# A change to a kernel

A Trainium2 kernel in raw Bass. Each change is traced through the code before it is run; then its result is given, and at the end why.

## The inputs

From the reference program:

~~~python
kernel_name = 'mk_early_fusion_d1_tok_img768_r4_2d7279'
~~~

The reference program's inputs, by name, type and shape:

~~~text
x: float32 [32, 3, 224, 224]
txt: float32 [32, 77, 192]
L0_tok_W: float32 [192, 768]
L0_tok_b: float32 [192]
L0_ffn_fc1_w: float32 [768, 192]
L0_ffn_fc1_b: float32 [768]
L0_ffn_fc2_w: float32 [192, 768]
L0_ffn_fc2_b: float32 [192]
L0_ffn_gate_pair: float32 [6, 2, 192]
L0_ffn_atom_in_w: float32 [5, 768, 192]
L0_ffn_atom_in_b: float32 [5, 768]
L0_ffn_atom_out_w: float32 [5, 192, 768]
L0_ffn_atom_out_b: float32 [5, 192]
L0_ffn_balance_bias: float32 [6, 2]
~~~

## The kernel

This version passes the check below. Parts that the changes do not touch are left out, as marked.

~~~python
from contextlib import ExitStack
import concourse.bass as bass
import concourse.mybir as mybir
ALU = mybir.AluOpType
ACT = mybir.ActivationFunctionType
AX = mybir.AxisListType
F32 = mybir.dt.float32
F16 = mybir.dt.float16
U32 = mybir.dt.uint32
ABSMAX = bass.bass_isa.ReduceOp.absmax
NB = 32
D = 192
NI = 196
S = 273
PD = 768
KP = PD // 128
HID = 768
KH = HID // 128
NCLS, NATOM = 6, 5
EPS = 1e-5
MB = NI - 128
MC = S - 256
GC = 7
PC = GC * MC
NC = -(-NB // GC)
PCL = (NB - (NC - 1) * GC) * MC
ONE, HI, HI2, LO2, LO1, VW = 1, 2, 194, 258, 322, 450
FLO2, FLO1, FW = 192, 256, 384
SCALE = D ** -0.5
SHIFT = 15 * 0.6931471805599453 - D ** 0.5
MASKED = -30000.0
TOP = 2.0 ** 14
COLS_A, COLS_B = S, S - 128
PCOL_B, PCOL_C, PCOLS = COLS_A, COLS_A + COLS_B, COLS_A + COLS_B + MC
N_STEP = NB * 2 // 4
PAIRS = [(0, 3), (0, 4), (1, 3), (1, 4), (2, 3), (2, 4)]
def atom_tokens(a):
    return (2 * a, 1, 2, 0) if a < 3 else (a - 3, 2, 3, 1)
def valid(n, last):
    return not isinstance(n, int) or 0 <= n < last
def after(n, least):
    return not isinstance(n, int) or n >= least
def build(nc, x, wtok, btok, txtb, txtc, fc1, b1, fc2, b2, gatew, gateb, ain1, ain2, abin,
          aout, about1, about2, out_ab, out_c, out_cls):
    split_c = nc.dram_tensor("split_c", [NC * PC, VW], F16).ap()
    attn_c = nc.dram_tensor("attn_c", [NC * PC, D], F32).ap()
    ctx = ExitStack()
    with ctx:
        def sb(name, shape, dt, within=ctx):
            return within.enter_context(nc.sbuf_tensor(name, shape, dt))
        def sem(name):
            return ctx.enter_context(nc.semaphore(name))
        bank = [ctx.enter_context(nc.psum_tensor(f"bank{b}", [128, 512], F32)) for b in range(8)]
# ... lines 54 to 56 left out
        ident = sb("ident", [128, 128], F16)
        ident32 = sb("ident32", [128, 128], F32)
        w1hi = sb("w1hi", [128, 2, HID], F16)
        w1lo = sb("w1lo", [128, 2, HID], F16)
        w2hi = sb("w2hi", [128, KH, D], F16)
        w2lo = sb("w2lo", [128, KH, D], F16)
        b1_sb = sb("b1_sb", [128, KH], F32)
        peak = sb("peak", [128, 3], F32)
# ... lines 65 to 71 left out
        x2 = sb("x2", [128, 2, 4, D], F32)
        v2 = sb("v2", [128, 2, 4, FW], F16)
        xt2 = sb("xt2", [128, 2, 3, 512], F16)
        st2 = sb("st2", [128, 4, 6], F32)
        mv2 = sb("mv2", [128, 4, 2], F32)
# ... lines 77 to 82 left out
        btok_sb = sb("btok_sb", [128, D], F32, actx)
        never = sb("never", [128, 128], F16, actx)
        v = sb("v", [128, 4, 2, VW], F16, actx)
        vcall = sb("vcall", [MC, NB, VW], F16, actx)
        vc = sb("vc", [MC, 2, VW], F16, actx)
        xt = sb("xt", [128, 2, 4, S + 1], F16, actx)
        ct = sb("ct", [128, 4, NC * PC], F16, actx)
        x32 = sb("x32", [128, 2, 2, D], F32, actx)
        p32 = sb("p32", [128, 2, PCOLS], F32, actx)
        phi = sb("phi", [128, 2, PCOLS], F16, actx)
        plo = sb("plo", [128, 2, PCOLS], F16, actx)
        xc32 = sb("xc32", [PC, NC, D], F32, actx)
        vcp = sb("vcp", [PC, NC, VW], F16, actx)
        ac = sb("ac", [MC, 2, D], F32, actx)
        st = sb("st", [128, 2, 6], F32, actx)
        mv = sb("mv", [128, 2, 2], F32, actx)
        ve = sb("ve", [128, 2], F32, actx)
        rstd = sb("rstd", [128, 2], F32, actx)
        stc = sb("stc", [PC, NC, 6], F32, actx)
        mvc = sb("mvc", [PC, NC, 2], F32, actx)
        vec = sb("vec", [PC, NC], F32, actx)
        rstdc = sb("rstdc", [PC, NC], F32, actx)
        rden = sb("rden", [128, 3], F32, actx)
        w1st = sb("w1st", [128, 2, HID], F32, actx)
# ... lines 107 to 109 left out
        g32 = sb("g32", [128, 3, 512], F32, bctx)
        ghi = sb("ghi", [128, 2, KH, 512], F16, bctx)
        glo = sb("glo", [128, 2, KH, 512], F16, bctx)
        acp = sb("acp", [PC, NC, D], F32, bctx)
        ain1_sb = sb("ain1_sb", [128, NATOM, HID], F32, bctx)
        ain2_sb = sb("ain2_sb", [64, NATOM, HID], F32, bctx)
# ... lines 116 to 118 left out
        about2_sb = sb("about2_sb", [64, NATOM], F32, bctx)
        hcls = sb("hcls", [96, 2, D], F32, bctx)
        xcls = sb("xcls", [96, 2, D], F32, bctx)
        gw_sb = sb("gw_sb", [96, 2, 2, D], F32, bctx)
        gb_sb = sb("gb_sb", [96, 2, 2], F32, bctx)
        scr = sb("scr", [96, D], F32, bctx)
        dots = sb("dots", [96, 2, 5], F32, bctx)
        sq = sb("sq", [96, 2, 3], F32, bctx)
        rn = sb("rn", [96, 2, 3], F32, bctx)
        lg = sb("lg", [96, 2, 8], F32, bctx)
        stk = sb("stk", [96, 2, 6], F32, bctx)
        mvk = sb("mvk", [96, 2, 2], F32, bctx)
        xct1 = sb("xct1", [128, NCLS, NB], F32, bctx)
        xct2 = sb("xct2", [64, NCLS, NB], F32, bctx)
        gt = sb("gt", [128, KH, 2, NCLS, NB], F32, bctx)
        cand1 = sb("cand1", [128, 2, NCLS, NB], F32, bctx)
        cand2 = sb("cand2", [64, 2, NCLS, NB], F32, bctx)
        ps_tok = [bank[0], bank[1]]
        ps_t = bank[2][:, :].bitcast(F16).rearrange("p (a k n) -> p a k n", a=2, k=4)
        ps_s = bank[3]
        ps_o, ps_oc = bank[4], bank[5]
        ps_t2 = [bank[b][:, :].bitcast(F16)[:, 0:768].rearrange("p (a k n) -> p a k n", a=2, k=3) for b in (2, 0)]
        ps_f1 = [bank[1], bank[6], bank[7]]
        ps_f2 = [bank[4], bank[5]]
        ps_ct = bank[3]
        ld_w = sem("ld_w")
        ld_x = [sem(f"ld_x{b}") for b in range(4)]
        ld_txtc = sem("ld_txtc")
        ld_txtb = [sem(f"ld_txtb{b}") for b in range(4)]
        ld_ffn = sem("ld_ffn")
        ld_split = sem("ld_split")
        st_split = sem("st_split")
        st_ac = [sem(f"st_ac{b}") for b in range(2)]
        ld_acp = sem("ld_acp")
        ld_atom = sem("ld_atom")
        ld_hcls = sem("ld_hcls")
        st_out = sem("st_out")
# ... lines 156 to 164 left out
        c_turned = sem("c_turned")
        c_kept = sem("c_kept")
        w_peak = sem("w_peak")
        w_peaks = sem("w_peaks")
# ... lines 169 to 171 left out
        tokb_done = sem("tokb_done")
        ha_ready = sem("ha_ready")
        hb_ready = sem("hb_ready")
        stat_done = sem("stat_done")
        mv_ready = sem("mv_ready")
# ... lines 177 to 180 left out
        vlo_ready = sem("vlo_ready")
        t_done = sem("t_done")
        xt_ready = sem("xt_ready")
        xtc_ready = sem("xtc_ready")
        vc_ready = sem("vc_ready")
        qk_done = sem("qk_done")
        p_exp = sem("p_exp")
        p_lo = sem("p_lo")
# ... lines 189 to 223 left out
        k_out = sem("k_out")
        def slots(eng, slot, between=None):
            for i in range(-2, 2):
                slot(0, i)
                if between and i == 0:
                    between()
            with eng.Fori(0, (NB - 4) // 4) as t:
                for c in range(2, 6):
                    slot(t, c)
            for i in range(NB - 2, NB):
                slot(0, i)
        last_step = N_STEP + 2
        def steps(eng, step, between=None):
            for s in range(-2, 2):
                step(0, s)
                if between and s == 1:
                    between()
            with eng.Fori(0, (N_STEP - 4) // 2) as t:
                for c in range(2, 4):
                    step(t, c)
            for s in range(N_STEP - 2, last_step + 1):
                step(0, s)
        def tiles(s):
            if isinstance(s, int) and s >= N_STEP:
                return (4, PC) if s == N_STEP else (1, PCL)
            return 4, 128
        def rows(s, k):
            if isinstance(s, int) and s >= N_STEP:
                return hc[0:tiles(s)[1], 4 * (s - N_STEP) + k, :]
            return h[:, s * 4 + k, :]
        def rows_all(s):
            n, m = tiles(s)
            if isinstance(s, int) and s >= N_STEP:
                return hc[0:m, 4 * (s - N_STEP):4 * (s - N_STEP) + n, :]
            return h[:, bass.ds(s * 4, 4), :]
        def tiles_before(s):
            return s * 4 if not isinstance(s, int) or s <= N_STEP + 1 else 4 * (N_STEP + 1) + 1
        def pairs_before(s):
            return s * 2 if not isinstance(s, int) or s <= N_STEP + 1 else 2 * (N_STEP + 1) + 1
        block = ctx.enter_context(nc.Block())
        @block.sync
        def _(eng):
# ... lines 266 to 272 left out
            eng.wait_ge(c_split, 2)
            eng.dma_start(split_c.rearrange("(c p) d -> p c d", p=PC), vcp[:, :, :]).then_inc(st_split, 16)
            eng.dma_start(x_sb[:, 2], x[2]).then_inc(ld_x[2], 16)
            eng.dma_start(x_sb[:, 3], x[3]).then_inc(ld_x[3], 16)
# ... lines 277 to 282 left out
            eng.dma_start(b2_sb[:, :], b2).then_inc(ld_ffn, 16)
            def slot(t, c):
                i = t * 4 + c
                if valid(i, NB) and valid(i + 6, NB) or isinstance(i, int) and -2 <= i < 0:
                    eng.wait_ge(tokb_done, i + 3)
                    eng.dma_start(x_sb[:, (c + 2) % 4], x[i + 6]).then_inc(ld_x[(c + 2) % 4], 16)
                if valid(i, NB):
                    eng.wait_ge(attn_added, 3 * (i + 1))
                    eng.dma_start(attn_c[bass.ds(i * MC, MC), :], ac[:, c % 2, :]).then_inc(st_ac[c % 2], 16)
                    if valid(i + 4, NB):
                        eng.dma_start(hs[MB:128, c % 4, 1, :], txtb[i + 4]).then_inc(ld_txtb[c % 4], 16)
            for i in range(-2, 2):
                slot(0, i)
            with eng.Fori(0, 6) as t:
                for c in range(2, 6):
                    slot(t, c)
            for i in range(26, NB):
                slot(0, i)
            for b in range(2):
                eng.wait_ge(st_ac[b], 16 * NB // 2)
            eng.dma_start(acp[:, 0:NC - 1, :],
                          attn_c[0:(NC - 1) * PC, :].rearrange("(c p) d -> p c d", p=PC)).then_inc(ld_acp, 16)
            eng.dma_start(acp[0:PCL, NC - 1, :], attn_c[(NC - 1) * PC:NB * MC, :]).then_inc(ld_acp, 16)
            for n in range(NCLS):
                eng.dma_start(hcls[32 * (n % 3):32 * (n % 3) + 32, n // 3, :],
                              h[n:n + 1, 0:2 * NB:2, :]).then_inc(ld_hcls, 16)
            eng.dma_start(gw_sb[:, :, :, :], gatew).then_inc(ld_hcls, 16)
            eng.dma_start(gb_sb[:, :, :], gateb).then_inc(ld_hcls, 16)
            for dst, src in ((ain1_sb[:, :, :], ain1), (ain2_sb[:, :, :], ain2), (abin_sb[:, :, :], abin),
                             (aout_sb[:, :, :, :], aout), (about1_sb[:, :], about1), (about2_sb[:, :], about2)):
                eng.dma_start(dst, src).then_inc(ld_atom, 16)
            def step(t, c):
                s = t * 2 + c
                if valid(s - 1, last_step):
                    n, m = tiles(s - 1)
                    eng.wait_ge(y_ready, tiles_before(s - 1) + n)
                    if isinstance(s, int) and s - 1 >= N_STEP:
                        g = 4 * (s - 1 - N_STEP)
                        dst = out_c[0:m, g:g + n, :]
                    else:
                        dst = out_ab[s - 1]
                    eng.dma_start(dst, rows_all(s - 1)).then_inc(st_out, 16)
            def class_out():
                eng.wait_ge(k_out, 4)
                eng.dma_start(out_cls, hcls[:, :, :]).then_inc(st_out, 16)
# ... lines 328 to 330 left out
        def _(eng):
            def tokens(t, c, half):
                n, b, m = t * 4 + c, c % 4, (128, MB)[half]
                if not valid(n, NB):
                    return
                if half == 0:
                    if isinstance(n, int) and n == 0:
                        eng.wait_ge(ld_w, 32)
                    eng.wait_ge(ld_x[b], (t + (c // 4 + 1)) * 16)
                if after(n, 1):
                    eng.wait_ge((ha_ready, hb_ready)[half], n)
                for k in range(KP):
                    mm = eng.matmul(ps_tok[half][0:m, 0:D], x_sb[:, b, k, 128 * half:128 * half + m],
                                    wtok_sb[:, k, :], start=(k == 0), stop=(k == KP - 1))
                mm.then_inc((toka_done, tokb_done)[half], 1)
            def turn(t, c):
                n, b = t * 4 + c, c % 4
                if not valid(n, NB):
                    return
                eng.wait_ge(vhi_ready, 2 * (n + 1))
                eng.wait_ge(vlo_ready, 2 * (n + 1))
                if after(n, 1):
                    eng.wait_ge(xt_ready, n)
                for a in range(2):
                    for k, src in enumerate(split_columns(v[:, b, a, :])):
                        mm = eng.transpose(ps_t[:, a, k, :], src, ident[:, :])
                mm.then_inc(t_done, 1)
            def split_columns(r):
                return r[:, HI:HI + 128], r[:, LO1:LO1 + 128], r[:, HI2:HI2 + 128], r[:, HI + 128:HI2 + 64]
            def product(out, b, t0, t1, s0, s1):
                X = xt[:, b]
                eng.matmul(out, X[:, 0, t0:t1], X[:, 0, s0:s1], start=True, stop=False)
                eng.matmul(out, X[:, 0, t0:t1], X[:, 1, s0:s1], start=False, stop=False)
                eng.matmul(out, X[:, 1, t0:t1], X[:, 0, s0:s1], start=False, stop=False)
                eng.matmul(out, X[:, 3, t0:t1], X[:, 2, s0:s1], start=False, stop=False)
                eng.matmul(out, X[64:128, 2, t0:t1], X[64:128, 3, s0:s1], start=False, stop=False)
            def scores(t, c):
                n, b = t * 4 + c, c % 2
                if not valid(n, NB):
                    return
                eng.wait_ge(xt_ready, n + 1)
                eng.wait_ge(xtc_ready, n + 1)
                if isinstance(n, int) and n == 0:
                    eng.wait_ge(masks_ready, 3)
                if after(n, 1):
                    eng.wait_ge(p_exp, 4 * n)
                for t0, t1, col, width in ((0, 128, 0, COLS_A), (128, 256, PCOL_B, COLS_B), (256, S, PCOL_C, MC)):
                    m = t1 - t0
                    product(ps_s[0:m, col:col + width], b, t0, t1, t0, S)
                    mm = eng.matmul(ps_s[0:m, col:col + m], ident[0:m, 0:m], never[0:m, 0:m],
                                    start=False, stop=True)
                mm.then_inc(qk_done, 1)
            def values(t, c):
                n, b, pb = t * 4 + c, c % 4, c % 2
                if not valid(n, NB):
                    return
                eng.wait_ge(p_exp, 4 * (n + 1))
                eng.wait_ge(p_lo, 2 * (n + 1))
                eng.wait_ge(vc_ready, n + 1)
                if after(n, 1):
                    eng.wait_ge(attn_added, 3 * n)
                blocks = ((128, 0), (128, PCOL_B - 128), (MC, PCOL_C - 256))
                for q, (s0, s1, out) in enumerate(((0, 128, ps_o[:, 0:D + 1]), (128, 256, ps_o[:, D + 1:2 * D + 2]),
                                                   (256, S, ps_oc[0:MC, 0:D + 1]))):
                    for r in range(q + 1):
                        m, col = blocks[r]
                        row = vc[:, pb, :] if r == 2 else v[:, b, r, :]
                        hi, lo = phi[0:m, pb, col + s0:col + s1], plo[0:m, pb, col + s0:col + s1]
                        eng.matmul(out, hi, row[:, ONE:HI2], start=(r == 0), stop=False)
                        eng.matmul(out, lo, row[:, ONE:HI2], start=False, stop=False)
                        eng.matmul(out[:, 129:D + 1], hi, row[:, LO2:LO1], start=False, stop=False)
                        mm = eng.matmul(out[:, 1:129], hi, row[:, LO1:VW], start=False, stop=(r == q))
                mm.then_inc(pv_done, 1)
            def turn_c():
                eng.wait_ge(masks_ready, 3)
                eng.wait_ge(c_split, 2)
                for g in range(NC):
                    if g:
                        eng.wait_ge(c_kept, g)
                    for k, src in enumerate(split_columns(vcp[:, g, :])):
                        mm = eng.transpose(ps_t[:, 0, k, 0:PC], src, ident[0:PC, 0:PC])
                    mm.then_inc(c_turned, 1)
                eng.wait_ge(c_kept, NC)
            def slot(t, c):
                tokens(t, c + 2, 0)
                turn(t, c + 1)
                if isinstance(t, int) and c == -2:
                    turn_c()
                tokens(t, c + 2, 1)
                scores(t, c + 1)
                values(t, c)
            slots(eng, slot)
            def turn2(t, c):
                s, b = t * 2 + c, c % 2
                if not valid(s, last_step):
                    return
                n, m = tiles(s)
                eng.wait_ge(v2hi_ready, s + 1)
                eng.wait_ge(v2lo_ready, 2 * (s + 1))
                if isinstance(s, int) and s == 0:
                    eng.wait_ge(attn_added, 3 * NB)
                if after(s, 1):
                    eng.wait_ge(xt2_ready, pairs_before(s))
                for k in range(n):
                    for j, src in enumerate((v2[0:m, b, k, 0:128], v2[0:m, b, k, FLO1:FW], v2[0:m, b, k, 128:FLO1])):
                        mm = eng.transpose(ps_t2[k // 2][:, k % 2, j, 0:m], src, ident[0:m, 0:m])
                    if k % 2 or k == n - 1:
                        mm.then_inc(t2_done, 1)
            def fc1_products(t, c):
                s, b = t * 2 + c, c % 2
                if not valid(s, last_step):
                    return
                n, m = tiles(s)
                N = n * m
# ... lines 445 to 447 left out
                X = xt2[:, b]
                for q in range(KH):
                    if after(s, 1) or q >= 3:
                        eng.wait_ge(gelu_done, s * KH + (q - 2))
                    out = ps_f1[q % 3][:, 0:N]
# ... lines 453 to 459 left out
            def fc2_products(t, c):
                s, b = t * 2 + c, c % 2
                if not valid(s, last_step):
                    return
                n, m = tiles(s)
                eng.wait_ge(ghi_ready, KH * (s + 1))
                eng.wait_ge(glo_ready, KH * (s + 1))
                if after(s, 1):
                    eng.wait_ge(y_ready, tiles_before(s))
                for k in range(n):
                    out = ps_f2[k // 2][0:m, D * (k % 2):D * (k % 2) + D]
                    for q in range(KH):
                        hi, lo = ghi[:, b, q, m * k:m * k + m], glo[:, b, q, m * k:m * k + m]
                        eng.matmul(out, hi, w2hi[:, q, :], start=(q == 0), stop=False)
                        eng.matmul(out, hi, w2lo[:, q, :], start=False, stop=False)
                        mm = eng.matmul(out, lo, w2hi[:, q, :], start=False, stop=(q == KH - 1))
                    if k % 2 or k == n - 1:
                        mm.then_inc(f2_done, 1)
            def step(t, c):
                turn2(t, c + 1)
                fc1_products(t, c)
                fc2_products(t, c - 1)
            def class_tokens():
                eng.wait_ge(k_xcls, 2)
                for j in range(2):
                    w = slice(96 * j, 96 * j + 96)
                    eng.transpose(ps_ct[:, w], xcls[:, j, 0:128], ident32[0:96, 0:96])
                    mm = eng.transpose(ps_ct[0:64, 192 + 96 * j:288 + 96 * j], xcls[:, j, 128:D],
                                       ident32[0:96, 0:96])
                mm.then_inc(k_turned, 1)
                eng.wait_ge(k_xct, 2)
                eng.wait_ge(ld_atom, 16 * 6)
                eng.wait_ge(gelu_done, 2 * KH)
                for a in range(NATOM):
                    n0, dn, n, _ = atom_tokens(a)
                    for q in range(KH):
# ... lines 496 to 500 left out
                        eng.matmul(out, ain1_sb[:, a, w], xct1[:, n0:n0 + dn * (n - 1) + 1:dn, :],
                                   start=True, stop=False)
                        mm = eng.matmul(out, ain2_sb[:, a, w], xct2[:, n0:n0 + dn * (n - 1) + 1:dn, :],
                                        start=False, stop=True)
                        if q % 3 == 2:
                            mm.then_inc(k_hid, 1)
                eng.wait_ge(k_gelu, NATOM * KH)
                for a in range(NATOM):
                    n0, dn, n, r = atom_tokens(a)
                    for half, (m, out) in enumerate(((128, ps_f1[0]), (64, ps_f1[1]))):
                        out = out[0:m, 0:384].rearrange("p (r n b) -> p r n b", r=2, n=NCLS)
                        for q in range(KH):
                            mm = eng.matmul(out[:, 1 - r, n0:n0 + dn * (n - 1) + 1:dn, :],
                                            aout_sb[:, a, q, 128 * half:128 * half + m],
                                            gt[:, q, 1 - r, n0:n0 + dn * (n - 1) + 1:dn, :],
                                            start=(q == 0), stop=(q == KH - 1))
                        mm.then_inc(k_cand, 1)
                eng.wait_ge(k_biased, 2 * NATOM)
                for j in range(2):
                    for r in range(2):
                        out = (ps_f1[2], ps_ct)[j][0:96, D * r:D * r + D]
                        eng.transpose(out[:, 0:128], cand1[:, r, 3 * j:3 * j + 3, :], ident32[:, :])
                        mm = eng.transpose(out[:, 128:D], cand2[:, r, 3 * j:3 * j + 3, :], ident32[0:64, 0:64])
                    mm.then_inc(k_back, 1)
                eng.wait_ge(k_out, 4)
            steps(eng, step, class_tokens)
        @block.scalar
        def _(eng):
            eng.wait_ge(c_norm, NC)
            eng.copy(vcp[:, :, HI:HI2], xc32[:, :, :]).then_inc(c_hi, 1)
            eng.copy(vcp[:, :, HI2:LO2], xc32[:, :, 128:D]).then_inc(c_hi, 1)
            def slot(t, c):
                n, b = t * 4 + (c + 1), (c + 1) % 2
                if valid(n, NB):
                    eng.wait_ge(qk_done, n + 1)
                    if after(n, 2):
                        eng.wait_ge(p_lo, 2 * (n - 1))
                        eng.wait_ge(pv_done, n - 1)
                    for dst in (p32, phi):
                        for m, c0, c1 in ((128, 0, PCOL_C), (MC, PCOL_C, PCOLS)):
                            eng.activation(dst[0:m, b, c0:c1], ps_s[0:m, c0:c1], ACT.Exp, bias=shift[0:m, 0:1],
                                           scale=SCALE).then_inc(p_exp, 1)
                n, b = t * 4 + (c + 2), (c + 2) % 4
                if valid(n, NB):
                    eng.wait_ge(x32_ready, 2 * (n + 1))
                    if after(n, 4):
                        eng.wait_ge(pv_done, n - 3)
                    eng.copy(v[:, b, :, HI:HI2], x32[:, c % 2, :, :]).then_inc(vhi_ready, 1)
                    eng.copy(v[:, b, :, HI2:LO2], x32[:, c % 2, :, 128:D]).then_inc(vhi_ready, 1)
            slots(eng, slot)
            def gelu(t, c, q):
                s = t * 2 + c
                N = tiles(s)[0] * tiles(s)[1]
                eng.wait_ge(f1_done, s * KH + (q + 1))
                if after(s, 1) or q >= 3:
                    eng.wait_ge(glo_ready, s * KH + (q - 2))
                eng.activation(g32[:, q % 3, 0:N], ps_f1[q % 3][:, 0:N], ACT.Gelu, bias=b1_sb[:, q:q + 1],
                               scale=down[:, 0:1]).then_inc(gelu_done, 1)
            def gelu_hi(t, c, q):
                s = t * 2 + c
                N = tiles(s)[0] * tiles(s)[1]
                eng.wait_ge(gelu_done, s * KH + (q + 1))
                if q == 0 and after(s, 2):
                    eng.wait_ge(f2_done, pairs_before(s - 1))
                eng.activation(ghi[:, c % 2, q, 0:N], g32[:, q % 3, 0:N], ACT.Copy,
                               scale=up[:, 3:4]).then_inc(ghi_ready, 1)
            def step(t, c):
                s = t * 2 + c
# ... lines 569 to 575 left out
                if valid(n, last_step):
                    k, m = tiles(n)
                    eng.wait_ge(x2_ready, tiles_before(n) + k)
                    if after(n, 2):
                        eng.wait_ge(t2_done, pairs_before(n - 1))
                    eng.copy(v2[0:m, c % 2, 0:k, 0:D], x2[0:m, c % 2, 0:k, :]).then_inc(v2hi_ready, 1)
            def class_tokens():
                eng.wait_ge(ld_atom, 16 * 6)
                for a in range(NATOM):
                    n0, dn, n, r = atom_tokens(a)
                    for q in range(KH):
                        eng.wait_ge(k_hid, 2 * a + q // 3 + 1)
                        src = ps_f1[(2 * a + q // 3) % 3][:, 96 * (q % 3):96 * (q % 3) + NB * n]
                        eng.activation(gt[:, q, r, n0:n0 + dn * (n - 1) + 1:dn, :],
                                       src.rearrange("p (n b) -> p n b", b=NB), ACT.Gelu,
                                       bias=abin_sb[:, a, q:q + 1]).then_inc(k_gelu, 1)
                eng.wait_ge(k_abs, 2)
                eng.activation(lg[:, :, 3], lg[:, :, 2], ACT.Tanh, scale=0.5).then_inc(k_tanh, 1)
                for a in range(NATOM):
                    n0, dn, n, r = atom_tokens(a)
                    for half, (m, src, dst, bias) in enumerate(((128, ps_f1[0], cand1, about1_sb),
                                                                (64, ps_f1[1], cand2, about2_sb))):
                        eng.wait_ge(k_cand, 2 * NATOM)
                        src = src[0:m, 0:384].rearrange("p (r n b) -> p r n b", r=2, n=NCLS)
                        eng.activation(dst[:, 1 - r, n0:n0 + dn * (n - 1) + 1:dn, :],
                                       src[:, 1 - r, n0:n0 + dn * (n - 1) + 1:dn, :], ACT.Identity,
                                       bias=bias[:, a:a + 1]).then_inc(k_biased, 1)
            steps(eng, step, class_tokens)
        @block.gpsimd
        def _(eng):
            eng.memset(half_neg[:, :], -0.5).then_inc(const_ready, 1)
            eng.memset(eps[:, :], EPS).then_inc(const_ready, 1)
            eng.memset(shift[:, :], SHIFT).then_inc(const_ready, 1)
            eng.memset(ident[:, :], 0.0).then_inc(const_ready, 1)
            eng.memset(ident32[:, :], 0.0).then_inc(const_ready, 1)
            eng.memset(never[:, :], 0.0).then_inc(const_ready, 1)
# ... lines 612 to 615 left out
            eng.wait_ge(const_ready, 10)
            eng.affine_select(out=ident[:, :], in_=ident[:, :], compare_op=ALU.not_equal, fill=1.0,
                              base=0, pattern=[[-1, 128]], channel_multiplier=1).then_inc(masks_ready, 1)
            eng.affine_select(out=ident32[:, :], in_=ident32[:, :], compare_op=ALU.not_equal, fill=1.0,
# ... lines 620 to 622 left out
            eng.wait_ge(c_mv, NC)
            eng.tensor_tensor(vec[:, :], mvc[:, :, 1], eps[0:PC, 0:NC], ALU.add).then_inc(c_ve, 1)
            eng.wait_ge(c_ve, 1)
            eng.tensor_tensor(rstdc[:, :], vec[:, :], half_neg[0:PC, 0:NC], ALU.pow).then_inc(c_rstd, 1)
            eng.wait_ge(c_hi, 2)
            eng.tensor_tensor(vcp[:, :, LO1:VW], xc32[:, :, 0:128], vcp[:, :, HI:HI + 128],
                              ALU.subtract).then_inc(c_split, 1)
            eng.tensor_tensor(vcp[:, :, LO2:LO1], xc32[:, :, 128:D], vcp[:, :, HI2:LO2],
                              ALU.subtract).then_inc(c_split, 1)
            def slot(t, c):
                n, b = t * 4 + (c + 1), (c + 1) % 2
                if valid(n, NB):
                    if isinstance(n, int) and n == 0:
                        eng.wait_ge(c_kept, NC)
                        eng.wait_ge(ld_split, 16)
                    if after(n, 2):
                        eng.wait_ge(qk_done, n - 1)
                    eng.tensor_copy(xt[:, b, :, 256:S], ct[:, :, bass.ds(n * MC, MC)]).then_inc(xtc_ready, 1)
                    if after(n, 2):
                        eng.wait_ge(pv_done, n - 1)
                    eng.tensor_copy(vc[:, b, :], vcall[:, n, :]).then_inc(vc_ready, 1)
                n, b = t * 4 + (c + 2), (c + 2) % 4
                if valid(n, NB):
                    eng.wait_ge(mv_ready, 2 * (n + 1))
                    eng.tensor_tensor(ve[:, :], mv[:, :, 1], eps[:, 0:2], ALU.add).then_inc(ve_ready, 1)
                    eng.wait_ge(ve_ready, n + 1)
                    eng.tensor_tensor(rstd[:, :], ve[:, :], half_neg[:, 0:2], ALU.pow).then_inc(rstd_ready, 1)
                    eng.wait_ge(vhi_ready, 2 * (n + 1))
                    eng.tensor_tensor(v[:, b, :, LO1:VW], x32[:, c % 2, :, 0:128], v[:, b, :, HI:HI + 128],
                                      ALU.subtract).then_inc(vlo_ready, 1)
                    eng.tensor_tensor(v[:, b, :, LO2:LO1], x32[:, c % 2, :, 128:D], v[:, b, :, HI2:LO2],
                                      ALU.subtract).then_inc(vlo_ready, 1)
            def weight_peaks():
                eng.wait_ge(w_peak, 3)
                eng.partition_all_reduce(peaks[:, 0:3], peak[:, :], 128, ABSMAX).then_inc(w_peaks, 1)
            slots(eng, slot, weight_peaks)
            def step(t, c):
                n, b = t * 2 + (c + 2), c % 2
                if not valid(n, last_step):
                    return
                k, m = tiles(n)
# ... lines 664 to 677 left out
            def class_rows():
                eng.wait_ge(k_dve, 4)
                eng.tensor_tensor(lg[:, :, 0], mvk[:, :, 1], eps[0:96, 0:2], ALU.add).then_inc(k_ve, 1)
                eng.wait_ge(k_ve, 1)
                eng.tensor_tensor(lg[:, :, 1], lg[:, :, 0], half_neg[0:96, 0:2], ALU.pow).then_inc(k_rstd, 1)
                eng.wait_ge(k_gates, 1)
                eng.tensor_tensor(rn[:, :, :], sq[:, :, :],
                                  half_neg[0:96, 0:6].rearrange("p (a b) -> p a b", a=2), ALU.pow).then_inc(k_rn, 1)
            steps(eng, step, class_rows)
        @block.vector
        def _(eng):
            eng.wait_ge(ld_txtc, 16)
            for g in range(NC):
                eng.bn_stats(stc[:, g, :], hc[:, g, :]).then_inc(c_stat, 1)
            for g in range(NC):
                eng.wait_ge(c_stat, g + 1)
                eng.bn_aggr(mvc[:, g, :], stc[:, g, :]).then_inc(c_mv, 1)
            eng.wait_ge(c_rstd, 1)
            for g in range(NC):
                eng.tensor_scalar(xc32[:, g, :], hc[:, g, :], mvc[:, g, 0:1], rstdc[:, g:g + 1],
                                  ALU.subtract, ALU.mult).then_inc(c_norm, 1)
            def keep_c():
                for g in range(NC):
                    eng.wait_ge(c_turned, g + 1)
                    eng.tensor_copy(ct[:, :, PC * g:PC * g + PC], ps_t[:, 0, :, 0:PC]).then_inc(c_kept, 1)
            def low_probs(t, c):
                n, b = t * 4 + c, c % 2
                if not valid(n, NB):
                    return
                eng.wait_ge(p_exp, 4 * (n + 1))
                if after(n, 2):
                    eng.wait_ge(pv_done, n - 1)
                for m, c0, c1 in ((128, 0, PCOL_C), (MC, PCOL_C, PCOLS)):
                    eng.tensor_tensor(plo[0:m, b, c0:c1], p32[0:m, b, c0:c1], phi[0:m, b, c0:c1],
                                      ALU.subtract).then_inc(p_lo, 1)
            def add_bias(t, c, half):
                n, b, m = t * 4 + c, c % 4, (128, MB)[half]
                if not valid(n, NB):
                    return
                done, ready = ((toka_done, ha_ready), (tokb_done, hb_ready))[half]
                eng.wait_ge(done, n + 1)
                eng.tensor_tensor(hs[0:m, b, half, :], ps_tok[half][0:m, 0:D], btok_sb[0:m, :],
                                  ALU.add).then_inc(ready, 1)
                if half:
                    eng.wait_ge(ld_txtb[b], (t + (c // 4 + 1)) * 16)
                eng.wait_ge(ready, n + 1)
                eng.bn_stats(st[:, half, :], hs[:, b, half, :]).then_inc(stat_done, 1)
            def aggregate(t, c, half):
                if valid(t * 4 + c, NB):
                    eng.bn_aggr(mv[:, half, :], st[:, half, :]).then_inc(mv_ready, 1)
            def statistics_there(t, c, half):
                n = t * 4 + c
                if valid(n, NB):
                    eng.wait_ge(stat_done, n * 2 + (half + 1))
            def keep_columns(t, c):
                n, b = t * 4 + c, c % 2
                if not valid(n, NB):
                    return
                eng.wait_ge(t_done, n + 1)
                if after(n, 2):
                    eng.wait_ge(qk_done, n - 1)
                eng.tensor_copy(xt[:, b, :, 0:256].rearrange("p k (a n) -> p a k n", a=2),
                                ps_t[:, :, :, :]).then_inc(xt_ready, 1)
            def normalise(t, c):
                n, b = t * 4 + c, c % 2
                if not valid(n, NB):
                    return
                eng.wait_ge(mv_ready, 2 * (n + 1))
                eng.wait_ge(rstd_ready, n + 1)
                if after(n, 2):
                    eng.wait_ge(vlo_ready, 2 * (n - 1))
                for a in range(2):
                    eng.tensor_scalar(x32[:, b, a, :], hs[:, c % 4, a, :], mv[:, a, 0:1], rstd[:, a:a + 1],
                                      ALU.subtract, ALU.mult).then_inc(x32_ready, 1)
            def add_attention(t, c):
                n, b = t * 4 + c, c % 2
                if not valid(n, NB):
                    return
                eng.wait_ge(pv_done, n + 1)
                eng.reciprocal(rden[:, 0:2], ps_o[:, 0:D + 2:D + 1]).then_inc(rden_ready, 1)
                eng.reciprocal(rden[0:MC, 2:3], ps_oc[0:MC, 0:1]).then_inc(rden_ready, 1)
                eng.wait_ge(rden_ready, 2 * (n + 1))
                for a in range(2):
                    eng.scalar_tensor_tensor(h[:, n * 2 + a, :], ps_o[:, (D + 1) * a + 1:(D + 1) * (a + 1)],
                                             rden[:, a:a + 1], hs[:, c % 4, a, :],
                                             ALU.mult, ALU.add).then_inc(attn_added, 1)
                if after(n, 2):
                    eng.wait_ge(st_ac[b], (t * 2 + c // 2) * 16)
                eng.tensor_scalar(ac[:, b, :], ps_oc[0:MC, 1:D + 1], rden[0:MC, 2:3], None,
                                  ALU.mult).then_inc(attn_added, 1)
            def slot(t, c):
                add_bias(t, c + 2, 0)
                if isinstance(t, int) and c == -2:
                    keep_c()
                statistics_there(t, c + 2, 0)
                keep_columns(t, c + 1)
                aggregate(t, c + 2, 0)
                add_bias(t, c + 2, 1)
                statistics_there(t, c + 2, 1)
                low_probs(t, c)
                aggregate(t, c + 2, 1)
                normalise(t, c + 2)
                add_attention(t, c)
            def split_weights():
                eng.wait_ge(ld_ffn, 64)
                eng.tensor_reduce(peak[:, 0:1], w1st[:, :, :], AX.XY, ALU.max, apply_absolute_value=True).then_inc(w_peak, 1)
                eng.tensor_reduce(peak[:, 1:2], b1_sb[:, :], AX.X, ALU.max, apply_absolute_value=True).then_inc(w_peak, 1)
                eng.tensor_reduce(peak[:, 2:3], w2st[:, :, :], AX.XY, ALU.max, apply_absolute_value=True).then_inc(w_peak, 1)
                eng.wait_ge(w_peaks, 1)
                eng.scalar_tensor_tensor(peaks[:, 3:4], peaks[:, 0:1], float(D), peaks[:, 1:2],
                                         ALU.mult, ALU.add).then_inc(w_pow, 1)
                eng.wait_ge(w_pow, 1)
                eng.tensor_scalar(peaks[:, :], peaks[:, :], 2.0 ** -60, None, ALU.max).then_inc(w_pow, 1)
                eng.wait_ge(w_pow, 2)
                eng.tensor_scalar(pow2[:, :].bitcast(U32), peaks[:, :].bitcast(U32), 0x7F800000, None,
                                  ALU.bitwise_and).then_inc(w_pow, 1)
                eng.wait_ge(w_pow, 3)
                eng.tensor_scalar(down[:, :], pow2[:, :], 1 / TOP, None, ALU.mult).then_inc(w_pow, 1)
                eng.wait_ge(w_pow, 4)
                eng.reciprocal(up[:, :], down[:, :]).then_inc(w_pow, 1)
                eng.wait_ge(w_pow, 5)
                eng.tensor_tensor(down[:, 1:2], down[:, 2:3], down[:, 3:4], ALU.mult).then_inc(w_pow, 1)
                eng.wait_ge(w_pow, 6)
                for src, hi, lo, k in ((w1st, w1hi, w1lo, 0), (w2st, w2hi, w2lo, 2)):
                    eng.tensor_scalar(hi[:, :, :], src[:, :, :], up[:, k:k + 1], None, ALU.mult).then_inc(w_split, 1)
                for n, (src, hi, lo, k) in enumerate(((w1st, w1hi, w1lo, 0), (w2st, w2hi, w2lo, 2))):
                    eng.wait_ge(w_split, n + 1)
                    eng.scalar_tensor_tensor(lo[:, :, :], src[:, :, :], up[:, k:k + 1], hi[:, :, :],
                                             ALU.mult, ALU.subtract).then_inc(w_split, 1)
            slots(eng, slot, split_weights)
            eng.wait_ge(attn_added, 3 * NB)
            def statistics(t, c):
                s = t * 2 + c
                if not valid(s, last_step):
                    return
                n, m = tiles(s)
# ... lines 814 to 823 left out
            def aggregate2(t, c):
                s = t * 2 + c
                if not valid(s, last_step):
                    return
                n, m = tiles(s)
                for k in range(n):
                    eng.bn_aggr(mv2[0:m, k, :], st2[0:m, k, :]).then_inc(mv2_ready, 1)
            def normalise2(t, c):
                s, b = t * 2 + c, c % 2
                if not valid(s, last_step):
                    return
                n, m = tiles(s)
                eng.wait_ge(mv2_ready, tiles_before(s) + n)
                eng.wait_ge(rstd2_ready, s + 1)
                if after(s, 2):
                    eng.wait_ge(v2lo_ready, 2 * (s - 1))
                for k in range(n):
                    eng.tensor_scalar(x2[0:m, b, k, :], rows(s, k), mv2[0:m, k, 0:1], rstd2[0:m, k:k + 1],
                                      ALU.subtract, ALU.mult).then_inc(x2_ready, 1)
            def keep_columns2(t, c):
                s, b = t * 2 + c, c % 2
                if not valid(s, last_step):
                    return
                n, m = tiles(s)
                if after(s, 2):
                    eng.wait_ge(f1_done, (s - 1) * KH)
                for j in range((n + 1) // 2):
                    w = min(2, n - 2 * j)
                    eng.wait_ge(t2_done, pairs_before(s) + (j + 1))
                    eng.tensor_copy(xt2[:, b, :, 2 * m * j:2 * m * j + w * m].rearrange("p k (a n) -> p a k n", a=w),
                                    ps_t2[j][:, 0:w, :, 0:m]).then_inc(xt2_ready, 1)
            def low_gelu(t, c, q):
                s = t * 2 + c
                if not valid(s, last_step):
                    return
                N = tiles(s)[0] * tiles(s)[1]
                eng.wait_ge(ghi_ready, s * KH + (q + 1))
                if q == 0 and after(s, 2):
                    eng.wait_ge(f2_done, pairs_before(s - 1))
                eng.scalar_tensor_tensor(glo[:, c % 2, q, 0:N], g32[:, q % 3, 0:N], up[:, 3:4],
                                         ghi[:, c % 2, q, 0:N], ALU.mult, ALU.subtract).then_inc(glo_ready, 1)
            def outputs(t, c):
                s = t * 2 + c
                if not valid(s, last_step):
                    return
                n, m = tiles(s)
                eng.wait_ge(h2b_ready, s + 1)
                for k in range(n):
                    if k % 2 == 0:
                        eng.wait_ge(f2_done, pairs_before(s) + (k // 2 + 1))
                    eng.scalar_tensor_tensor(rows(s, k), ps_f2[k // 2][0:m, D * (k % 2):D * (k % 2) + D],
                                             down[0:m, 1:2], rows(s, k), ALU.mult, ALU.add).then_inc(y_ready, 1)
            def step(t, c):
                statistics(t, c + 2)
                keep_columns2(t, c + 1)
                aggregate2(t, c + 2)
                for q in range(3):
                    low_gelu(t, c, q)
                normalise2(t, c + 2)
                for q in range(3, KH):
                    low_gelu(t, c, q)
                outputs(t, c - 1)
# ... lines 886 to 914 left out
                def linked(ins):
                    link[0] += 1
                    ins.then_inc(k_dve, 1)
                    eng.wait_ge(k_dve, link[0])
# ... lines 919 to 939 left out
_OUT_AB = (N_STEP, 128, 4, D)
_OUT_C = (PC, NC, D)
_OUT_CLS = (96, 2, D)
def kernel(**inputs):
# ... lines 944 to 956 left out
    def per_class(w):
        w = w.reshape(2, 3, 1, *w.shape[1:]).swapaxes(0, 1)
        w = np.broadcast_to(w, (3, 2, NB) + w.shape[3:])
        return w.swapaxes(1, 2).reshape(96, 2, *w.shape[3:])
# ... lines 961 to 981 left out
    for name, val in laid.items():
        val = np.ascontiguousarray(val)
        arrays[f"in_{name}"] = val
        args.append(nc.dram_tensor(f"in_{name}", val.shape, mb.dt.from_np(val.dtype), kind="ExternalInput").ap())
    for name, shape in (("ab", _OUT_AB), ("c", _OUT_C), ("cls", _OUT_CLS)):
        args.append(nc.dram_tensor(f"out_{name}", shape, F32, kind="ExternalOutput").ap())
# ... lines 988 to 996 left out
~~~

## The check

Each version is built for the chip and then run in the instruction-level simulator with its race detector on. The run must end, and the outputs must be finite and agree with the reference within bounds. A version can fail by a data race, a semaphore race, a deadlock, NaN or inf, wrong values, a read of memory that it has not written, or a refusal by the build. The simulator fills memory that was never written with NaN and refuses most reads of bytes that still belong to an earlier tile.

## Change 1, to the kernel above

~~~diff
--- before.py
+++ after.py
@@ -350,7 +350,7 @@
                 eng.wait_ge(vhi_ready, 2 * (n + 1))
                 eng.wait_ge(vlo_ready, 2 * (n + 1))
                 if after(n, 1):
-                    eng.wait_ge(xt_ready, n)
+                    eng.wait_ge(xt_ready, 2 * n)
                 for a in range(2):
                     for k, src in enumerate(split_columns(v[:, b, a, :])):
                         mm = eng.transpose(ps_t[:, a, k, :], src, ident[:, :])
@@ -368,7 +368,7 @@
                 n, b = t * 4 + c, c % 2
                 if not valid(n, NB):
                     return
-                eng.wait_ge(xt_ready, n + 1)
+                eng.wait_ge(xt_ready, 2 * (n + 1))
                 eng.wait_ge(xtc_ready, n + 1)
                 if isinstance(n, int) and n == 0:
                     eng.wait_ge(masks_ready, 3)
@@ -413,12 +413,12 @@
                 eng.wait_ge(c_kept, NC)
             def slot(t, c):
                 tokens(t, c + 2, 0)
+                tokens(t, c + 2, 1)
                 turn(t, c + 1)
                 if isinstance(t, int) and c == -2:
                     turn_c()
-                tokens(t, c + 2, 1)
+                values(t, c)
                 scores(t, c + 1)
-                values(t, c)
             slots(eng, slot)
             def turn2(t, c):
                 s, b = t * 2 + c, c % 2
@@ -529,8 +529,16 @@
             eng.wait_ge(c_norm, NC)
             eng.copy(vcp[:, :, HI:HI2], xc32[:, :, :]).then_inc(c_hi, 1)
             eng.copy(vcp[:, :, HI2:LO2], xc32[:, :, 128:D]).then_inc(c_hi, 1)
-            def slot(t, c):
-                n, b = t * 4 + (c + 1), (c + 1) % 2
+            def keep_columns_b(t, c):
+                n, b = t * 4 + c, c % 2
+                if not valid(n, NB):
+                    return
+                eng.wait_ge(t_done, n + 1)
+                if after(n, 2):
+                    eng.wait_ge(qk_done, n - 1)
+                eng.copy(xt[:, b, :, 128:256], ps_t[:, 1]).then_inc(xt_ready, 1)
+            def exponents(t, c):
+                n, b = t * 4 + c, c % 2
                 if valid(n, NB):
                     eng.wait_ge(qk_done, n + 1)
                     if after(n, 2):
@@ -540,13 +548,18 @@
                         for m, c0, c1 in ((128, 0, PCOL_C), (MC, PCOL_C, PCOLS)):
                             eng.activation(dst[0:m, b, c0:c1], ps_s[0:m, c0:c1], ACT.Exp, bias=shift[0:m, 0:1],
                                            scale=SCALE).then_inc(p_exp, 1)
-                n, b = t * 4 + (c + 2), (c + 2) % 4
+            def high_parts(t, c):
+                n, b = t * 4 + c, c % 4
                 if valid(n, NB):
                     eng.wait_ge(x32_ready, 2 * (n + 1))
                     if after(n, 4):
                         eng.wait_ge(pv_done, n - 3)
                     eng.copy(v[:, b, :, HI:HI2], x32[:, c % 2, :, :]).then_inc(vhi_ready, 1)
                     eng.copy(v[:, b, :, HI2:LO2], x32[:, c % 2, :, 128:D]).then_inc(vhi_ready, 1)
+            def slot(t, c):
+                keep_columns_b(t, c + 1)
+                high_parts(t, c + 2)
+                exponents(t, c + 1)
             slots(eng, slot)
             def gelu(t, c, q):
                 s = t * 2 + c
@@ -718,9 +731,13 @@
                 eng.wait_ge(done, n + 1)
                 eng.tensor_tensor(hs[0:m, b, half, :], ps_tok[half][0:m, 0:D], btok_sb[0:m, :],
                                   ALU.add).then_inc(ready, 1)
+            def statistics1(t, c, half):
+                n, b = t * 4 + c, c % 4
+                if not valid(n, NB):
+                    return
                 if half:
                     eng.wait_ge(ld_txtb[b], (t + (c // 4 + 1)) * 16)
-                eng.wait_ge(ready, n + 1)
+                eng.wait_ge((ha_ready, hb_ready)[half], n + 1)
                 eng.bn_stats(st[:, half, :], hs[:, b, half, :]).then_inc(stat_done, 1)
             def aggregate(t, c, half):
                 if valid(t * 4 + c, NB):
@@ -736,8 +753,7 @@
                 eng.wait_ge(t_done, n + 1)
                 if after(n, 2):
                     eng.wait_ge(qk_done, n - 1)
-                eng.tensor_copy(xt[:, b, :, 0:256].rearrange("p k (a n) -> p a k n", a=2),
-                                ps_t[:, :, :, :]).then_inc(xt_ready, 1)
+                eng.tensor_copy(xt[:, b, :, 0:128], ps_t[:, 0]).then_inc(xt_ready, 1)
             def normalise(t, c):
                 n, b = t * 4 + c, c % 2
                 if not valid(n, NB):
@@ -749,13 +765,17 @@
                 for a in range(2):
                     eng.tensor_scalar(x32[:, b, a, :], hs[:, c % 4, a, :], mv[:, a, 0:1], rstd[:, a:a + 1],
                                       ALU.subtract, ALU.mult).then_inc(x32_ready, 1)
-            def add_attention(t, c):
-                n, b = t * 4 + c, c % 2
+            def denominators(t, c):
+                n = t * 4 + c
                 if not valid(n, NB):
                     return
                 eng.wait_ge(pv_done, n + 1)
                 eng.reciprocal(rden[:, 0:2], ps_o[:, 0:D + 2:D + 1]).then_inc(rden_ready, 1)
                 eng.reciprocal(rden[0:MC, 2:3], ps_oc[0:MC, 0:1]).then_inc(rden_ready, 1)
+            def add_attention(t, c):
+                n, b = t * 4 + c, c % 2
+                if not valid(n, NB):
+                    return
                 eng.wait_ge(rden_ready, 2 * (n + 1))
                 for a in range(2):
                     eng.scalar_tensor_tensor(h[:, n * 2 + a, :], ps_o[:, (D + 1) * a + 1:(D + 1) * (a + 1)],
@@ -766,16 +786,19 @@
                 eng.tensor_scalar(ac[:, b, :], ps_oc[0:MC, 1:D + 1], rden[0:MC, 2:3], None,
                                   ALU.mult).then_inc(attn_added, 1)
             def slot(t, c):
+                low_probs(t, c)
                 add_bias(t, c + 2, 0)
+                statistics1(t, c + 2, 0)
+                statistics_there(t, c + 2, 0)
+                add_bias(t, c + 2, 1)
+                aggregate(t, c + 2, 0)
+                statistics1(t, c + 2, 1)
                 if isinstance(t, int) and c == -2:
                     keep_c()
-                statistics_there(t, c + 2, 0)
+                statistics_there(t, c + 2, 1)
                 keep_columns(t, c + 1)
-                aggregate(t, c + 2, 0)
-                add_bias(t, c + 2, 1)
-                statistics_there(t, c + 2, 1)
-                low_probs(t, c)
                 aggregate(t, c + 2, 1)
+                denominators(t, c)
                 normalise(t, c + 2)
                 add_attention(t, c)
             def split_weights():
~~~

### Trace

1. The diff, hunk by hunk.
- `turn` (TensorE): the wait on `xt_ready` goes from `n` to `2 * n`. It guards the overwrite of `ps_t` (bank 2).
- `scores`: the wait on `xt_ready` goes from `n + 1` to `2 * (n + 1)`. It guards the reads of `xt[:, b]`.
- TensorE `slot`: the order becomes tokens half 0, tokens half 1, turn, (turn_c), values(c), scores(c+1).
- ScalarE: a new `keep_columns_b` copies `ps_t[:, 1]` into `xt[:, b, :, 128:256]` and increments `xt_ready`. The old body is split into `exponents` and `high_parts`, and the slot order is keep_columns_b(c+1), high_parts(c+2), exponents(c+1).
- VectorE `add_bias`: the `bn_stats` part moves to `statistics1` (`hs`, `st`, `ld_txtb`, `ha_ready`/`hb_ready`).
- VectorE `keep_columns`: it now copies only `ps_t[:, 0]` into `xt[:, b, :, 0:128]`.
- `denominators` is split out of `add_attention` (`rden`, banks 4 and 5).
- VectorE `slot` is reordered, with `low_probs(t, c)` first.

2. Operands of the two copies. `ps_t = bank[2][:, :].bitcast(F16).rearrange("p (a k n) -> p a k n", a=2, k=4)` has 1024 fp16 per partition, so n = 128. `ps_t[:, 0]` is [128, 4, 128] at bytes 0 to 1023 of bank 2. `ps_t[:, 1]` has the same shape at bytes 1024 to 2047 of the same bank. The destinations `xt[:, b, :, 0:128]` and `xt[:, b, :, 128:256]` are [128, 4, 128] in SBUF, and together they cover what the old rearranged copy covered, with a selecting the column half. The Trainium skill, page "PSUM — Partial Sum Buffer", states that ScalarE may read PSUM in any dtype at an element-aligned address. Shapes and engines are therefore legal. `turn` writes both halves (`for a in range(2)`) before `t_done` is incremented on its last transpose.

3. Does the first slot make progress? Slot i = -2.
- TensorE: tokens(0,0), tokens(0,1), turn(-1) skipped, `turn_c`.
- VectorE: low_probs(-2) skipped; add_bias(0,0) needs `toka_done >= 1`, add_bias(0,1) needs `tokb_done >= 1`. Both are now issued before `turn_c`. Then `keep_c` answers `c_turned` with `c_kept`.
- ScalarE: keep_columns_b(-1) skipped; high_parts(0) needs `x32_ready >= 2` from normalise(0), which comes later in the same VectorE slot and needs `rstd_ready >= 1` from GpSimd slot -2, which needs `mv_ready >= 2`. Both aggregates precede normalise.
No cycle forms in this slot.

4. Does slot i = -1 make progress, and what touches bank 2?
- TensorE: tokens(1,0) needs `ha_ready >= 1`, tokens(1,1) needs `hb_ready >= 1`, both from slot -2. turn(0) needs `vhi_ready >= 2` and `vlo_ready >= 2`, then raises `t_done` to 1. scores(0) needs `xt_ready >= 2`.
- ScalarE: its first instruction of this slot is `eng.wait_ge(t_done, n + 1)` with n = 0. `after(0, 2)` is false, so the next is `eng.copy(xt[:, b, :, 128:256], ps_t[:, 1])`.
- VectorE: after the statistics of item 1, `keep_columns(0)` does `eng.wait_ge(t_done, n + 1)` and then `eng.tensor_copy(xt[:, b, :, 0:128], ps_t[:, 0])`.
Both copies are released by the same value, `t_done >= 1`, and `xt_ready` reaches 2, so scores(0) can run.

5. Is either copy ordered after the other? The VectorE waits of this slot up to the copy in `keep_columns(0)` are on `toka_done`, `ha_ready`, `stat_done`, `tokb_done`, `ld_txtb`, `hb_ready` and `t_done`. None of these is incremented by ScalarE, and none descends from the ScalarE copy of item 0, since TensorE issued tokens(1,·) and turn(0) before any wait on `xt_ready`. The ScalarE waits before its copy are `c_norm`, `x32_ready >= 2` (normalise(0), slot -2) and `t_done >= 1`, all earlier than the VectorE copy. The first point that joins the two is `eng.wait_ge(xt_ready, 2 * (n + 1))` in scores(0), which lies after both. The two reads are unordered.

6. Does it matter that both are reads of disjoint bytes? Both cover partitions 0 to 127, so all four quadrants of bank 2. The same PSUM page states that any two different engines on one bank and quadrant at once raise a collision error, a ScalarE read against a VectorE read included, whether they touch the same bytes or disjoint columns, and that colliding readers mostly receive wrong data. Its rule is to guard by bank and quadrant, not by address. Bytes 0 to 1023 and 1024 to 2047 lie in one 2 KiB bank. In the passing code only VectorE read bank 2. This is an unordered PSUM bank conflict between ScalarE and VectorE, first at item n = 0.

7. A middle trip, n = 10 (slot i = 9). Both copies need `t_done >= 11` and `qk_done >= 9`. VectorE's `low_probs(9)` needs `p_exp >= 40`, which comes from ScalarE's exponents(9) in slot 8, before keep_columns_b(10) is issued. That orders nothing against the copy itself. The conflict repeats for every item up to n = 31.

8. Is the doubled `xt_ready` count ambiguous? It now has two incrementing engines. turn(n) needs 2n. Increments for item n need `t_done >= n + 1`, which only turn(n) gives. So 2n can be reached only by both copies of items 0 to n-1. scores(n) needs 2(n+1) and is issued before turn(n+1), so item n+1 cannot contribute. Every wait is on an even value, and the order of the two increments within a pair does not change what the value means. The final count is 64, met by scores(31).

9. The reordered steady state, slot i.
- values(i) needs `p_exp >= 4(i+1)` from ScalarE slot i-1, and `p_lo >= 2(i+1)` from `low_probs(i)`, now first in VectorE slot i. It also needs `attn_added >= 3i` from slot i-1.
- scores(i+1) needs `p_exp >= 4(i+1)` to reuse bank 3, already met.
- exponents(i+1) needs `pv_done >= i` and `p_lo >= 2i`, both earlier.
- ScalarE high_parts(i+2) now precedes exponents(i+1) and needs normalise(i+2), which follows denominators(i) and so `pv_done >= i+1`. values(i) does not depend on anything in ScalarE slot i except through turn(i+1), whose inputs come from slot i-1. The chain is long but acyclic.

10. Moved VectorE reads. `statistics1` keeps both waits of the old code, `ld_txtb` and the ready semaphore. Each `aggregate` still follows its `statistics_there`. `rden` is rewritten by denominators(n) after `pv_done >= n + 1`, and values(n) waited for `attn_added >= 3n`, so the readers of item n-1 are complete. The write to `xt[:, b]` on ScalarE is covered by `qk_done >= n - 1`. The phase-two functions are partly left out and are not touched by the diff.

11. Weighing. No deadlock appeared in steps 3, 4 and 9, the operands are legal, and the `xt_ready` counts hold. The fault found is the pair of unordered reads of bank 2 by ScalarE and VectorE, present in the dependency structure on every schedule from item 0. The forecast is a failure by PSUM bank conflict. The remaining doubt is whether the detector reports a read against a read on disjoint bytes.

Verdict before the run: it fails with a data race (chance of passing: 12 in 100).

### Result

The version failed with a data race.

~~~text
PsumBankConflict: PSUM bank conflict (core 0): DVE READ(bank2) and the earlier Activation READ(bank2) both use PSUM bank 2, partitions 0-31, and nothing orders them: the earlier instruction is Activation instruction #5 and engine DVE is only synchronized with Activation instructions through #4.
Prior Instruction I-2131 : ACT TensorCopy wait:S[t_done]>=1 out=[dt.float16@xt_set+128:[[2192, 128], [274, 4], [1, 128]]] in=[dt.float16@bank2_set+512:[[1024, 128], [1, 512]]]  update:S[xt_ready]++1
Current Instruction I-3053 : DVE TensorCopy wait:S[t_done]>=1 out=[dt.float16@xt_set:[[2192, 128], [274, 4], [1, 128]]] in=[dt.float16@bank2_set:[[1024, 128], [1, 512]]]  update:S[xt_ready]++1
~~~

## Trying a fix

Step 5 found it: I-2131 on Activation and I-3053 on DVE both wait only `S[t_done]>=1`, then read bank 2, partitions 0-31 included. While both copies read bank 2, one must finish first. Making ScalarE wait for VectorE's increment preserves the split and fits both slot orders.

~~~diff
--- before.py
+++ after.py
@@ -537,4 +537,5 @@
                 if after(n, 2):
                     eng.wait_ge(qk_done, n - 1)
+                eng.wait_ge(xt_ready, n * 2 + 1)
                 eng.copy(xt[:, b, :, 128:256], ps_t[:, 1]).then_inc(xt_ready, 1)
             def exponents(t, c):
~~~

`turn(n)` starts at 2n, so VectorE alone can raise `xt_ready` to 2n + 1 and ScalarE then raises it to 2n + 2. The next bank 2 write still waits for both. The new wait needs `keep_columns`, which precedes `normalise` and needs nothing from ScalarE's current slot, so no cycle appears. The remaining risk is a fault in the reordered slots that the early stop hid. Chance of passing: 90 in 100.

The patched version passed the check.

The run confirms that the fault is gone and that no further fault shows in this check; the patched version was not run on a chip. The patch cures the fault: the copies now read bank 2 one after the other. It gives up the overlap of the two copies of one item and keeps the split and the reordering. A wait on the VectorE side for ScalarE's copy would serve as well.

## Why change 1 failed

The rule that decides the case comes from the Trainium skill, page "PSUM — Partial Sum Buffer": two engines may not access one bank and quadrant at once, even when both read disjoint columns. Before the change one VectorE copy read both halves of `ps_t`, so no second reader existed. A chip would be harmed whenever the copies overlap in time: that page reports a collision error and mostly wrong data for colliding readers (not run).

The trace in hindsight. The forecast was right, and steps 5 and 6 decided it; both hold. The result settles the doubt of step 11: the detector reports a read against a read on disjoint bytes. The message's count of ScalarE instructions agrees with the printed lines: the copy is the fifth, after the two `vcp` copies and the two copies of `high_parts` for item 0. Step 8, which holds, also served the repair: since `turn(n)` starts from a count of 2n, the value 2n + 1 in the patched version can come only from VectorE's copy of item n. The pass agrees with steps 3, 4 and 9, which found no deadlock in the new order of the slots.

To carry over. When a PSUM evacuation is split between ScalarE and VectorE, check that the two parts lie in different banks or quadrants, or that a semaphore orders one copy after the other; disjoint columns of one bank and a shared wait on the producer do not separate them.
